# A change to a kernel

A Trainium2 kernel in raw Bass. Each change is traced through the code before it is run; then its result is given, and at the end why.

## The inputs

The reference program's inputs, by name, type and shape:

~~~text
x: float32 [2, 256, 128]
ctx_1024: float32 [2, 512, 128]
mask_BxSxS2_bk1: bool [2, 256, 512]
L0_attn_ln1_g: float32 [128]
L0_attn_ln1_b: float32 [128]
L0_attn_ln_g: float32 [128]
L0_attn_ln_b: float32 [128]
L0_attn_w1_w: float32 [128, 128]
L0_attn_w1_b: float32 [128]
L0_attn_v1_w: float32 [128, 128]
L0_attn_v1_b: float32 [128]
L0_attn_w2_w: float32 [128, 128]
L0_attn_w2_b: float32 [128]
L0_attn_conv_w: float32 [128, 1, 3]
L0_attn_dt_w: float32 [128, 128]
L0_attn_dt_b: float32 [128]
L0_attn_Bp_w: float32 [128, 16]
L0_attn_Bp_b: float32 [16]
L0_attn_Cp_w: float32 [128, 16]
L0_attn_Cp_b: float32 [16]
L0_attn_A_log: float32 [128, 16]
L0_attn_D_p: float32 [128]
L0_attn_ln2_g: float32 [128]
L0_attn_ln2_b: float32 [128]
L0_attn_ff1_w: float32 [128, 384]
L0_attn_ff1_b: float32 [384]
L0_attn_ff2_w: float32 [384, 128]
L0_attn_ff2_b: float32 [128]
L0_xattn_cos: float32 [512, 32]
L0_xattn_sin: float32 [512, 32]
L0_xattn_ln_lat_g: float32 [128]
L0_xattn_ln_lat_b: float32 [128]
L0_xattn_ln_ctx_g: float32 [128]
L0_xattn_ln_ctx_b: float32 [128]
L0_xattn_Wq: float32 [128, 1024]
L0_xattn_Wkv: float32 [128, 2048]
L0_xattn_Wo: float32 [1024, 128]
L0_xattn_bo: float32 [128]
L0_ffn_router_w: float32 [8, 128]
L0_ffn_expert_w1: float32 [8, 512, 128]
L0_ffn_expert_w2: float32 [8, 128, 512]
L1_attn_Wd_q_w: float32 [128, 64]
L1_attn_Wd_q_b: float32 [64]
L1_attn_Wu_q_w: float32 [64, 128]
L1_attn_Wu_q_b: float32 [128]
L1_attn_Wq_r_w: float32 [64, 128]
L1_attn_Wq_r_b: float32 [128]
L1_attn_Wk_r_w: float32 [128, 128]
L1_attn_Wk_r_b: float32 [128]
L1_attn_Wd_kv_w: float32 [128, 64]
L1_attn_Wd_kv_b: float32 [64]
L1_attn_Wu_k_w: float32 [64, 128]
L1_attn_Wu_k_b: float32 [128]
L1_attn_Wu_v_w: float32 [64, 128]
L1_attn_Wu_v_b: float32 [128]
L1_attn_Wo_w: float32 [128, 128]
L1_attn_Wo_b: float32 [128]
L1_xattn_Wq: float32 [128, 16, 8]
L1_xattn_bq: float32 [16, 8]
L1_xattn_Wk: float32 [128, 16, 8]
L1_xattn_bk: float32 [16, 8]
L1_xattn_Wv: float32 [128, 16, 8]
L1_xattn_bv: float32 [16, 8]
L1_xattn_Wo: float32 [16, 8, 128]
L1_xattn_bo: float32 [128]
L1_ffn_gate_w: float32 [32, 128]
L1_ffn_e_bias: float32 [32]
L1_ffn_up_w: float32 [32, 64, 128]
L1_ffn_down_w: float32 [32, 128, 64]
L1_ffn_shared_up_w: float32 [256, 128]
L1_ffn_shared_down_w: float32 [128, 256]
~~~

## The kernel

This version passes the check below. Parts that the changes do not touch are left out, as marked.

~~~python
from contextlib import ExitStack
import numpy as np
from concourse import mybir
P = 128
D = 128
B, T = 2, 256
N = B * T
NJ = N // P
CS = 512
NC_TILES = B * CS // P
STATE = 16
GD = P // STATE
NG = D // GD
H = 16
DH0 = 64
DH = 8
NPAIR = H // 2
# ... lines 18 to 20 left out
E0, F0 = 8, 512 // P
E1, I1 = 32, 64
C1 = E1 * I1 // P
# ... lines 24 to 41 left out
NORMS = ("ln1", "ln", "ctx", "ln2", "post0", "lat", "post1", "post2", "post3", "post4", "post5")
def program(nc, a, out):
    f32, bf16, u8 = mybir.dt.float32, mybir.dt.bfloat16, mybir.dt.uint8
    ALU, ACT, AX = mybir.AluOpType, mybir.ActivationFunctionType, mybir.AxisListType
    ctx = ExitStack()
    with ctx:
        def sb(name, shape, dt=f32):
            return ctx.enter_context(nc.sbuf_tensor(name, shape, dt))
        def sem(name):
            return ctx.enter_context(nc.semaphore(name))
# ... lines 52 to 73 left out
        w_x1 = sb("w_x1", [P, 4, D])
# ... lines 75 to 81 left out
        attn_w = region("attn_w", 5 * 8 * P)
        w_x0 = attn_w(0, [P, NPAIR, 5, P])
# ... lines 84 to 89 left out
        v1 = {L: late(at, [P, nt, (H + 1) * 2 * DH])
              for L, nt, at in (("x", NC_TILES, 4096), ("a", NJ, 4096 + NC_TILES * (H + 1) * 2 * DH))}
        v1_all = late(4096, [P, (NC_TILES + NJ) * (H + 1) * 2 * DH])
# ... lines 93 to 96 left out
        def v(name, i=0, rows=P):
            at = VEC[name][0] + i
            return vec[0:rows, at:at + 1]
        def rv4(name):
            return rowv[:, ROWV.index(name):ROWV.index(name) + 1, :].broadcast_to([P, NJ, D])
        x = sb("x", [P, NJ, D])
        x2 = sb("x2", [P, NJ, D])
        resid = sb("resid", [P, NJ, D])
        summed = sb("summed", [P, NJ, D])
        normed = sb("normed", [P, NJ, D])
        stats = sb("stats", [P, NC_TILES, 6])
        meanvar = sb("meanvar", [P, len(NORMS), NC_TILES, 2])
        rstd = sb("rstd", [P, len(NORMS), NC_TILES])
        vareps = sb("vareps", [P, NC_TILES])
        neghalf = sb("neghalf", [P, NC_TILES])
# ... lines 112 to 115 left out
        x1p = mid(0, [P, B, T + 2])
# ... lines 117 to 129 left out
        ctx_r = region("ctx_r", 3 * 1024)
        rope0 = ctx_r(0, [P, 2, CS])
        cxnT = ctx_r(1024, [P, B * CS])
# ... lines 133 to 139 stand in the diff
        qT0 = big1(4096, [P, 2, N])
        ex = big1(5120, [P, 3, 1024])
        v0 = mid(0, [P, 2, NC_TILES, 2, DH0])
# ... lines 143 to 145 left out
        rden = sb("rden", [P, NJ, H])
        aoT = big2(4096, [P, NPAIR, N])
        sc0 = sb("sc0", [P, NJ, 2 * E0])
        top0 = sb("top0", [P, NJ, 8])
        pick0 = sb("pick0", [P, NJ, 8])
        mark0 = sb("mark0", [P, NJ, 2 * E0])
        g0 = sb("g0", [P, 4, NJ, E0])
        den0 = sb("den0", [P, 2, NJ])
        eh0 = big1(0, [P, 2, F0, N])
        ks = {"a": big2(0, [P, H, N], bf16), "x": big1(0, [P, H, B * CS], bf16)}
        kxf = big2(4096, [P, B * CS])
        kxr = big2(4096 + B * CS, [P, B * CS])
# ... lines 158 to 162 left out
        og = mid(3840, [P, H // 4, N])
        mx = {"a": sb("mx_a", [P, NJ, H]), "x": sb("mx_x", [P, NJ, H])}
        ao1 = x2[:, :, :].rearrange("p j (h d) -> p j h d", h=H)
        aoT1 = w_mix[:, 0:NJ, :].rearrange("p a b -> p (a b)")
        mq8 = mid(0, [P, NJ, CS], u8)
        mk8 = mid(512, [P, B, CS // P, T], u8)
        mq = big2(7168, [P, NJ, CS], bf16)
        mk = sel(0, [P, B, CS // P, T], bf16)
# ... lines 171 to 177 left out
        hh = big2(0, [P, C1, N])
        hsh = big1(0, [P, SH, N])
        ps = ctx.enter_context(nc.psum_tensor("ps", [P, 8, 512], f32))
        scr = {k: nc.dram_tensor(f"parts_{k}", [P, PARTS, w], bf16, kind="Internal").ap()
               for k, w in (("qa", N), ("ka", N), ("qx", N), ("kx", B * CS))}
        ld = {k: sem(f"loaded_{k}") for k in (
            "x", "vec", "rowv", "ident", "mix", "sel", "cx", "cxT", "ff", "rope0", "x0", "e0", "a1",
            "x1", "mask", "e1", "ones_a", "ones_x")}
        norm_var = sem("norm_var")
        norm_rstd = sem("norm_rstd")
        norm_out = sem("norm_out")
        consts = sem("consts")
        dve_own, act_own, pool_own = sem("dve_own"), sem("act_own"), sem("pool_own")
        S = {k: sem(k) for k in (
            "xmT_ps", "xmT", "w1_ps", "v1_ps", "x1p_done", "conv_done", "xc_done", "gate_done",
            "dt_ps", "z_done", "BC_ps", "BC_done", "negA", "lg_done", "delta_parts", "dx_parts",
            "spread_d", "spread_x", "dA_done", "dBx_done", "scan_done", "hC_done", "y_ps",
            "yv_done", "mo_ps", "res_ready", "x2_done", "hT_ps", "hT", "ff_ps", "ff_act", "ff2_ps",
            "cxnT_ps", "cxnT_done", "latT_ps", "latT",
            "k0_ps", "k0_mul", "k0_done", "q0_ps", "q0_done", "v0_ps", "v0_done", "s0_ps", "e0_exp",
            "e0_clip", "e0_used", "e0_sum", "e0_tot", "o0_ps", "o0_norm", "y0_ps",
            "xT_ps", "xT_done", "r0_ps", "r0_max", "r0_exp", "up0_ps", "up0_act", "dn0_ps",
            "dn0_acc", "stored",
            "cdown_ps", "cdown_done", "qa_ps", "qa_done", "va_ps", "va_done", "qx_ps", "qx_done",
            "kx_ps", "kx_done", "vx_ps", "vx_done", "mask_done",
            "g1_ps", "g1_exp", "cmb_done", "cmbT_ps", "cms_done", "up1_ps", "relu_done", "cb_ps",
            "h1_done", "sq_even", "sq_odd", "y1_ps", "rope_signed", "ones")}
        for L in "ax":
            for k in ("q_parts", "k_parts", "q_scr", "k_scr", "q_stack", "k_stack", "smax_ps",
# ... lines 207 to 212 stand in the diff
                count[0] += 1
                ins.then_inc(chain, 1)
                eng.wait_ge(chain, count[0])
            return link
        ORDER = [4 * (s % 4) + s // 4 for s in range(NG)]
        NX = {"a": NORMS.index("post2"), "x": NORMS.index("post3")}
        KEYS = {"a": T, "x": CS}
# ... lines 220 to 236 left out
        block = ctx.enter_context(nc.Block())
        def stack(eng, L, which, pieces):
            s = f"{L}_{which}"
            eng.wait_ge(S[f"{s}_scr"], 16)
            dst = qs if which == "q" else ks[L]
            for c in pieces:
                part = c // PARTS if which == "q" else c % PARTS
                eng.dma_start(dst[DH * c:DH * c + DH, :, :],
                              scr[which + L][:, part, :].rearrange("(h d) t -> d h t", d=DH)
                              ).then_inc(S[f"{s}_stack"], 16)
        @block.sync
        def _(sp):
# ... lines 249 to 257 left out
            sp.dma_start(w_x1[:], a["w_x1"]).then_inc(ld["x1"], 16)
            sp.dma_start(rope0[:], a["rope0"]).then_inc(ld["rope0"], 16)
            sp.dma_start(w_x0[:], a["w_x0"]).then_inc(ld["x0"], 16)
# ... lines 261 to 270 left out
            def park(L, which):
                s = f"{L}_{which}"
                sp.wait_ge(S[f"{s}_parts"], 1)
                sp.dma_start(scr[which + L], parts1[which + L]).then_inc(S[f"{s}_scr"], 16)
            def spread_max(L):
                for k in range(NB):
                    b, h0 = k // 2, HB * (k % 2)
                    sp.wait_ge(S[f"{L}_nm_done"], k + 1)
# ... lines 279 to 288 stand in the diff
            sp.dma_start(w_dn1, a["w_dn1"]).then_inc(ld["e1"], 16)
# ... lines 290 to 300 stand in the diff
            stack(sp, "x", "q", range(0, 5))
# ... lines 302 to 308 stand in the diff
        def _(pool):
            link = own(pool, pool_own)
            nc.gpsimd.memset(neghalf[:], -0.5).then_inc(consts, 1)
# ... lines 312 to 318 left out
            def root(name):
                k = NORMS.index(name)
                nt = NC_TILES if name == "ctx" else NJ
                pool.wait_ge(norm_var, k + 1)
                link(nc.gpsimd.tensor_scalar(vareps[:, 0:nt], meanvar[:, k, 0:nt, 1], EPS, None,
                                             ALU.add))
                nc.gpsimd.tensor_tensor(rstd[:, k, 0:nt], vareps[:, 0:nt], neghalf[:, 0:nt],
# ... lines 326 to 328 left out
            root("ln")
            root("ctx")
# ... lines 331 to 333 left out
            for s in range(NG):
# ... lines 335 to 339 left out
                nc.gpsimd.tensor_tensor(hC[:, s % 8, :], hs[:, s % 4, :], Cn[:],
                                        ALU.mult).then_inc(S["hC_done"], 1)
            root("ln2")
# ... lines 343 to 345 left out
            def rotated0(c, b):
                n = B * c + b
# ... lines 348 to 350 left out
                nc.gpsimd.tensor_tensor(kT0[:, c % 2, b * CS:(b + 1) * CS], kt1[:, n % 2, :],
                                        kt2[:, n % 2, :], ALU.add).then_inc(S["k0_done"], 1)
            for b in range(B):
                rotated0(0, b)
            root("post0")
# ... lines 356 to 362 stand in the diff
                b, s = divmod(u, 2)
                pool.wait_ge(S["e0_clip"], n + 1)
                if n >= 2:
# ... lines 366 to 376 left out
                if u < 2 and 2 <= c + 1 < NPAIR:
                    rotated0(c + 1, u)
            root("post1")
            link(nc.gpsimd.memset(sel1, -FAR))
# ... lines 381 to 390 stand in the diff
                pool.wait_ge(S["relu_done"], m + 1)
                nc.gpsimd.tensor_tensor(hidden(m), rl[:, m % 4, :], rl[:, m % 4, :],
                                        ALU.mult).then_inc(S["sq_odd"], 1)
            root("post5")
        @block.scalar
        def _(act):
            link = own(act, act_own)
            def to_cols(dst, bank, ready, done, scale=None, bias=None, n=1):
                act.wait_ge(S[ready], n)
                if scale is None:
                    nc.scalar.activation(dst, ps[:, bank, :], ACT.Copy).then_inc(S[done], 1)
                else:
                    nc.scalar.activation(dst, ps[:, bank, :], ACT.Identity, scale=scale,
                                         bias=bias).then_inc(S[done], 1)
            act.wait_ge(ld["vec"], 16)
            to_cols(xT[:], 0, "xmT_ps", "xmT", v("ln_g"), v("ln_b"))
            act.wait_ge(S["w1_ps"], 1)
            act.wait_ge(consts, 7)
            nc.scalar.activation(x1p[:, :, 1:T + 1], ps[:, 1, :].rearrange("p (b t) -> p b t", b=B),
                                 ACT.Identity, bias=v("w1_b")).then_inc(S["x1p_done"], 1)
            act.wait_ge(S["v1_ps"], 1)
            nc.scalar.activation(gate[:], ps[:, 2, :], ACT.Silu, bias=v("v1_b")
# ... lines 413 to 421 left out
            nc.scalar.activation(dtmp[:, 2, :], dtmp[:, 1, :], ACT.Ln, bias=1.0
                                 ).then_inc(S["lg_done"], 1)
            act.wait_ge(S["BC_ps"], 1)
            nc.scalar.activation(Bn[:], ps[:, 4, :], ACT.Identity, bias=v("Bp_b")
                                 ).then_inc(S["BC_done"], 1)
            nc.scalar.activation(Cn[:], ps[:, 5, :], ACT.Identity, bias=v("Cp_b")
# ... lines 428 to 435 left out
            for i in range(2):
                to_cols(cxnT[:, i * 512:(i + 1) * 512], 6 + i, "cxnT_ps", "cxnT_done",
                        v("ctx_g"), v("ctx_b"), i + 1)
            def evac0(c, kind):
# ... lines 440 to 445 left out
                elif kind in ("v0", "v1"):
# ... lines 447 to 450 left out
                    elif c == 0:
# ... lines 452 to 455 left out
                    ).then_inc(S["v0_done"], 1)
            for kind in ("v0", "v1"):
                evac0(0, kind)
            to_cols(xT[:], 0, "hT_ps", "hT", v("ln2_g"), v("ln2_b"))
            for c in range(FF):
                act.wait_ge(S["ff_ps"], c + 1)
                nc.scalar.activation(ffh[:, c, :], ps[:, 1 + c, :], ACT.Gelu, bias=v("ff1_b", c)
# ... lines 463 to 465 left out
            to_cols(xT[:], 0, "latT_ps", "latT", v("lat_g"), v("lat_b"))
            evac0(0, "q")
            for c in range(NPAIR):
                for u in range(4):
# ... lines 470 to 475 left out
                                         ps[:, 2 * (n % 2):2 * (n % 2) + 2, :], ACT.Exp
                                         ).then_inc(S["e0_exp"], 1)
                    if c < NPAIR - 1:
# ... lines 479 to 484 stand in the diff
            for e in range(E0):
                for c in range(F0):
                    n = F0 * e + c
                    act.wait_ge(S["up0_ps"], n + 1)
                    if e >= 2:
# ... lines 490 to 499 stand in the diff
                nc.scalar.activation(cq[:, i, :], ps[0:64, 1 + i, :], ACT.Identity,
                                     bias=v(name, rows=64)).then_inc(S["cdown_done"], 1)
            def attend(L):
                nk = KEYS[L] // P
                scale = 1.0 / float(np.sqrt(np.float32(H + 64 + 64))) if L == "a" else 1.0
                for n in range(B * (H // 4) * nk):
# ... lines 506 to 513 left out
            stack(act, "a", "q", range(5, 9))
            stack(act, "a", "k", range(5, 9))
            attend("a")
            to_cols(xT[:], 0, "xT_ps", "xT_done", n=3)
            stack(act, "x", "q", range(5, 9))
            attend("x")
            to_cols(xT[:], 0, "xT_ps", "xT_done", n=4)
# ... lines 521 to 523 left out
            for m in range(SH + C1):
# ... lines 525 to 534 left out
        def _(dve):
            link = own(dve, dve_own)
            def layernorm(name, src, dst, meanwhile=None):
                k = NORMS.index(name)
                nt = src.shape[1]
                for j in range(nt):
                    ins = nc.vector.bn_stats(stats[:, j, :], src[:, j, :])
                link(ins)
                for j in range(nt):
                    ins = nc.vector.bn_aggr(meanvar[:, k, j, :], stats[:, j, :])
                ins.then_inc(norm_var, 1)
                dve.wait_ge(norm_var, k + 1)
                if meanwhile:
# ... lines 548 to 557 stand in the diff
                link(nc.vector.tensor_copy(parts[1], rest))
                nc.vector.tensor_tensor(parts[2], rest, parts[1], ALU.subtract).then_inc(done, 1)
            dve.wait_ge(ld["x"], 16)
            layernorm("ln1", x[:], normed)
            dve.wait_ge(ld["rowv"], 16)
            link(nc.vector.tensor_tensor(normed[:], normed[:], rv4("ln1_g"), ALU.mult))
            link(nc.vector.tensor_tensor(summed[:], normed[:], rv4("ln1_b"), ALU.add))
            layernorm("ln", summed[:], normed)
            dve.wait_ge(ld["cx"], 16)
            layernorm("ctx", cx, cx)
            dve.wait_ge(ld["vec"], 16)
            dve.wait_ge(S["x1p_done"], 1)
            cv3 = cv[:, :, :].rearrange("p i (b t) -> p i b t", b=B)
            link(nc.vector.tensor_scalar(cv3[:, 0], x1p[:, :, 0:T], v("conv", 0), None, ALU.mult))
            link(nc.vector.scalar_tensor_tensor(cv3[:, 1], x1p[:, :, 1:T + 1], v("conv", 1),
                                                cv3[:, 0], ALU.mult, ALU.add))
            nc.vector.scalar_tensor_tensor(cv3[:, 0], x1p[:, :, 2:T + 2], v("conv", 2), cv3[:, 1],
                                           ALU.mult, ALU.add).then_inc(S["conv_done"], 1)
# ... lines 576 to 582 left out
            split(dl[:, 0, :], [dparts[:, 0, i, :] for i in range(3)], dtmp[:, 0, :],
                  S["delta_parts"])
            dve.wait_ge(S["xc_done"], 1)
            link(nc.vector.tensor_tensor(dl[:, 1, :], dl[:, 0, :], xc[:], ALU.mult))
            split(dl[:, 1, :], [dparts[:, 1, i, :] for i in range(3)], dtmp[:, 1, :], S["dx_parts"])
            dve.wait_ge(S["BC_done"], 1)
            for s in range(NG):
# ... lines 590 to 592 left out
                nc.vector.tensor_tensor(dBx[:, s % 2, :], ps[:, 2 + s % 2, :], Bn[:],
                                        ALU.mult).then_inc(S["dBx_done"], 1)
# ... lines 595 to 617 left out
            nc.vector.tensor_scalar(rope0[:, 1, :], rope0[:, 1, :], v("rope_sign"), None,
                                    ALU.mult).then_inc(S["rope_signed"], 1)
            dve.wait_ge(S["rope_signed"], 1)
            def rotary(c, b):
                n = B * c + b
                for i, dst in enumerate((kt1, kt2)):
# ... lines 624 to 626 left out
                    nc.vector.tensor_tensor(dst[:, n % 2, :], ps[:, 6 + i, :], rope0[:, i, :],
                                            ALU.mult).then_inc(S["k0_mul"], 1)
# ... lines 629 to 636 left out
            def normed0(c, b):
                dve.wait_ge(S["o0_ps"], 2 * c + b + 1)
                dst = aoT[:, c, b * T:(b + 1) * T]
                link(nc.vector.reciprocal(dst, ps[:, 4 + b, T:2 * T]))
                nc.vector.tensor_tensor(dst, ps[:, 4 + b, 0:T], dst, ALU.mult
                                        ).then_inc(S["o0_norm"], 1)
# ... lines 643 to 657 left out
            normed0(NPAIR - 1, 1)
            add_and_norm(6, "y0_ps", 1, 3, "post1")
            dve.wait_ge(S["r0_ps"], 1)
            dve.wait_ge(consts, 7)
            link(nc.vector.tensor_copy(sc0[:, :, 0:E0], ps[:, 4, 0:NJ * E0].rearrange(
                "p (j e) -> p j e", j=NJ)))
            for j in range(NJ):
                ins = nc.vector.max(top0[:, j, :], sc0[:, j, 0:E0])
# ... lines 666 to 670 left out
            nc.vector.tensor_tensor(g0[:, 0], sc0[:, :, 0:E0],
                                    top0[:, :, 0:1].broadcast_to([P, NJ, E0]), ALU.subtract
# ... lines 673 to 675 left out
            link(nc.vector.scalar_tensor_tensor(g0[:, 2], mark0[:, :, 0:E0], 0.5 * FAR, g0[:, 1],
                                                ALU.is_ge, ALU.mult))
            link(nc.vector.tensor_reduce(den0[:, 0, :], g0[:, 2], AX.X, ALU.add))
            link(nc.vector.reciprocal(den0[:, 1, :], den0[:, 0, :]))
            link(nc.vector.tensor_tensor(
                g0[:, 3], g0[:, 2],
                den0[:, 1, :].rearrange("p (j o) -> p j o", o=1).broadcast_to([P, NJ, E0]), ALU.mult))
            for e in range(E0):
                dve.wait_ge(S["dn0_ps"], e + 1)
                if e:
                    dve.wait_ge(S["dn0_acc"], e)
                for j in range(NJ):
                    ins = nc.vector.scalar_tensor_tensor(
                        summed[:, j, :], ps[:, 5 + e % 2, j * D:(j + 1) * D], g0[:, 3, j, e:e + 1],
                        summed[:, j, :] if e else x[:, j, :], ALU.mult, ALU.add)
                ins.then_inc(S["dn0_acc"], 1)
                if e == 0:
                    dve.wait_ge(ld["mask"], 48)
# ... lines 694 to 699 stand in the diff
                return v1[L][:, :, 0:H * 2 * DH].rearrange("p j (h w) -> p j h w", h=H)[:, :, :, 0:DH]
            def rotated(i, biases, dst, done):
                dve.wait_ge(S["qa_ps"], i + 1)
                cos = rope1[:, 0:1, :].broadcast_to([P, B, T])
                sin = rope1[:, 1:2, :].broadcast_to([P, B, T])
                by_b = lambda t: t.rearrange("p (b t) -> p b t", b=B)
                nc.vector.scalar_tensor_tensor(by_b(dtmp[:, 0, :]), by_b(ps[:, 4, :]), v(biases[1]),
                                               cos, ALU.add, ALU.mult)
                link(nc.vector.scalar_tensor_tensor(by_b(dtmp[:, 1, :]), by_b(ps[:, 5, :]),
                                                    v(biases[2]), sin, ALU.add, ALU.mult))
                link(nc.vector.scalar_tensor_tensor(dtmp[:, 2, :], ps[:, 3, :], v(biases[0]),
                                                    dtmp[:, 0, :], ALU.add, ALU.add))
                nc.vector.tensor_tensor(dst, dtmp[:, 2, :], dtmp[:, 1, :], ALU.add).then_inc(done, 1)
                dve.wait_ge(done, i + 1)
            dve.wait_ge(S["ones"], 1)
            for i in range(2):
# ... lines 716 to 726 stand in the diff
            rotated(1, ("Wu_k_b", "Wk_r_b", "Wk_s_b"), qf[:, 1, :], S["qa_done"])
            split(qf[:, 1, :], [parts1["ka"][:, i, :] for i in range(3)], cv[:, 1, :], S["a_k_parts"])
            dve.wait_ge(S["va_ps"], 1)
            nc.vector.tensor_tensor(
                values_of("a"), ps[:, 6, :].rearrange("p (j h d) -> p j h d", j=NJ, h=H),
                rv4("Wu_v_b").rearrange("p j (h d) -> p j h d", h=H), ALU.add
            ).then_inc(S["va_done"], 1)
            def row_max(L, m, k, i):
# ... lines 735 to 737 left out
                bank = row_bank(L, m)
                dve.wait_ge(S[f"{L}_smax_ps"], m + 1)
                dst = mx[L][:, 2 * b + q, h:h + heads]
                if L == "x":
                    nc.vector.tensor_tensor_reduce(ps[:, bank, :], ps[:, bank, :],
                                                   mq[:, 2 * b + q, :], 1.0, -FAR, ALU.add, ALU.max,
                                                   dst).then_inc(S[f"{L}_redmax"], 1)
                else:
                    nc.vector.tensor_reduce(
                        dst, ps[:, bank, :].rearrange("p (h k) -> p h k", h=heads), AX.X, ALU.max
                    ).then_inc(S[f"{L}_redmax"], 1)
            def minus_max(L, k):
# ... lines 750 to 753 left out
                link(nc.vector.tensor_scalar(nm[:, m, 0, :], ps[0:HB, MT_BANK[k], 0:T], -1.0, None,
                                             ALU.mult))
                split(nm[:, m, 0, :], [nmp[:, m, i, :] for i in range(3)],
                      nm[:, m, 1, :], S[f"{L}_nm_done"])
            def attend(L, factor):
# ... lines 759 to 764 left out
                for n in range(B * 4 * nk):
# ... lines 766 to 822 left out
            for j in range(NJ):
                ins = nc.vector.tensor_tensor(
                    sel1[:, 0, j, 0:E1].rearrange("p (g i) -> p g i", i=4), sc[:, j],
                    best[:, j, :].rearrange("p (g o) -> p g o", o=1).broadcast_to([P, 8, 4]),
                    ALU.mult)
# ... lines 828 to 836 left out
            link(nc.vector.scalar_tensor_tensor(lg1[:, 0], sel1[:, 1, :, 0:E1], 0.5 * FAR, lg1[:, 2],
                                                ALU.is_ge, ALU.mult))
# ... lines 839 to 841 left out
            link(nc.vector.tensor_tensor(
                lg1[:, 1], lg1[:, 0],
                den0[:, 1, :].rearrange("p (j o) -> p j o", o=1).broadcast_to([P, NJ, E1]),
                ALU.mult))
            nc.vector.tensor_scalar(cmb[:], lg1[:, 1], 2.5, None, ALU.mult).then_inc(S["cmb_done"], 1)
            dve.wait_ge(S["cmbT_ps"], 1)
            link(nc.vector.tensor_copy(cmp_[:, 0, :], ps[0:E1, 4, :]))
            link(nc.vector.tensor_tensor(cmf[:, 1, :], ps[0:E1, 4, :], cmp_[:, 0, :], ALU.subtract))
            link(nc.vector.tensor_copy(cmp_[:, 1, :], cmf[:, 1, :]))
            link(nc.vector.tensor_tensor(cmp_[:, 2, :], cmf[:, 1, :], cmp_[:, 1, :], ALU.subtract))
# ... lines 852 to 854 left out
            for c in range(C1):
# ... lines 856 to 859 left out
                nc.vector.tensor_tensor(hh[:, c, :], ps[:, 5 + c % 2, :], hh[:, c, :],
                                        ALU.mult).then_inc(S["h1_done"], 1)
            dve.wait_ge(S["y1_ps"], 1)
            link(nc.vector.tensor_tensor(flat(summed), ps[:, 7, :], flat(x), ALU.add))
            layernorm("post5", summed[:], normed)
        @block.tensor
# ... lines 866 to 873 stand in the diff
                for j in range(NJ):
                    for c, (lhs, rhs) in enumerate(zip(cols, w)):
                        ins = mm(ps[:, bank, j * D:(j + 1) * D], lhs[:, j * P:(j + 1) * P], rhs,
# ... lines 877 to 889 stand in the diff
            mm(ps[:, 3, :], w_mix[:, 2, :], xc[:]).then_inc(S["dt_ps"], 1)
            mm(ps[:, 4, :], w_mix[:, 3, :], xc[:])
            mm(ps[:, 5, :], w_mix[:, 4, :], xc[:]).then_inc(S["BC_ps"], 1)
# ... lines 893 to 895 left out
            def y_of(s0):
# ... lines 897 to 899 left out
                for q in range(4):
                    ins = mm(ps[32 * q:32 * q + 32, 4, :], sel_y[:, s0 // 4, :],
                             hC[:, (s0 + q) % 8, :], s0 == 0, s0 == NG - 4)
                ins.then_inc(S["y_ps"], 1)
            for s, g in enumerate(ORDER):
                if s >= 2:
                    pe.wait_ge(S["dA_done"], s - 1)
                for i in range(PARTS):
                    ins = mm(ps[:, s % 2, :], sel_g[:, g, :], dparts[:, 0, i, :], i == 0,
# ... lines 909 to 914 left out
                for i in range(PARTS):
                    ins = mm(ps[:, 2 + s % 2, :], sel_g[:, g, :], dparts[:, 1, i, :], i == 0,
# ... lines 917 to 920 left out
            def project0(c, step):
                if step < 2:
                    n = B * c + step
                    for i in range(2):
# ... lines 925 to 931 stand in the diff
                           ).then_inc(S["k0_ps"], 1)
                elif step == 2:
                    pe.wait_ge(S["k0_mul"], 2 * (B * c + 1) + 2)
                    mm(ps[:, 6, :], w_x0[:, c, 3, :], xT[:]).then_inc(S["q0_ps"], 1)
# ... lines 936 to 939 left out
            def values0(c, i):
                for k in range(4):
                    t = 4 * i + k
                    ins = mm(ps[:, 7 - i, k * P:(k + 1) * P], cxnT[:, t * P:(t + 1) * P],
                             w_x0[:, c, 2, :])
# ... lines 945 to 947 left out
            for i in range(B):
                values0(0, i)
            y_of(NG - 4)
# ... lines 951 to 958 stand in the diff
                mm(ps[:, 1 + c, :], w_ff[:, c, :], xT[:]).then_inc(S["ff_ps"], 1)
            project0(0, 1)
            pe.wait_ge(S["ff_act"], FF)
            to_rows(4, [ffh[:, c, :] for c in range(FF)], [w_ff[:, FF + c, :] for c in range(FF)],
                    "ff2_ps")
            def logits0(n):
# ... lines 965 to 968 left out
                for r in range(2):
                    for k in range(2):
                        at = b * CS + (2 * s + k) * P
                        ins = mm(ps[:, 2 * (n % 2) + r, k * T:(k + 1) * T],
# ... lines 973 to 975 left out
            def mix0(n):
# ... lines 977 to 979 left out
                if s == 0 and c:
                    pe.wait_ge(S["o0_norm"], 2 * (c - 1) + b + 1)
                for k in range(2):
                    for r in range(2):
                        e = ex[:, n % 3, r * 512 + k * T:r * 512 + (k + 1) * T]
# ... lines 985 to 990 stand in the diff
                    ins = mm(ps[64 * r:64 * r + 64, 4 + b, T:2 * T], ones0,
                             etot[:, b, r * T:(r + 1) * T], False, True, True)
                ins.then_inc(S["o0_ps"], 1)
            pe.wait_ge(S["k0_mul"], 4)
# ... lines 995 to 1002 stand in the diff
            pe.wait_ge(S["k0_done"], 2)
            pe.wait_ge(S["q0_done"], 1)
            pe.wait_ge(consts, 7)
            logits0(0)
            for n in range(4 * NPAIR):
                c, u = divmod(n, 4)
                if 2 <= c + 1 < NPAIR:
                    project0(c + 1, u)
# ... lines 1011 to 1016 stand in the diff
                    logits0(n + 1)
                if u == 0:
                    pe.wait_ge(S["v0_done"], 2 * (c + 1))
                mix0(n)
                if u == 2:
                    denominators0(c, 0)
# ... lines 1023 to 1035 stand in the diff
            def up0(e):
                for c in range(F0):
                    n = F0 * e + c
                    if n >= 3:
                        pe.wait_ge(S["up0_act"], n - 2)
                    mm(ps[:, n % 3, :], w_up0[:, e, c * P:(c + 1) * P], xT[:]
                       ).then_inc(S["up0_ps"], 1)
            up0(0)
            for e in range(E0):
                if e + 1 < E0:
                    up0(e + 1)
                pe.wait_ge(S["up0_act"], F0 * (e + 1))
                if e >= 2:
# ... lines 1049 to 1069 stand in the diff
                mm(ps[0:64, 1 + i, :], w_a1[:, 64 * i:64 * i + 64], xT[:]).then_inc(S["cdown_ps"], 1)
            pe.wait_ge(S["cdown_done"], 1)
            pe.wait_ge(S["vx_done"], 2)
            for i in range(3):
                ins = mm(ps[:, 3 + i, :], w_u1[:, i, :], cq[:, 0, :])
            ins.then_inc(S["qa_ps"], 1)
            pe.wait_ge(S["cdown_done"], 2)
            for j in range(NJ):
                ins = mm(ps[:, 6, j * D:(j + 1) * D], cq[:, 1, j * P:(j + 1) * P], w_u1[:, 4, :])
            ins.then_inc(S["va_ps"], 1)
            pe.wait_ge(S["qa_done"], 1)
            mm(ps[:, 3, :], w_u1[:, 3, :], cq[:, 1, :])
            mm(ps[:, 4, :], w_a1[:, 128:256], xT[:])
            mm(ps[:, 5, :], w_a1[:, 256:384], xT[:]).then_inc(S["qa_ps"], 1)
            def attend(L):
# ... lines 1085 to 1088 left out
                def rows(m, k, i):
# ... lines 1090 to 1093 left out
                    bank = row_bank(L, m)
                    if m >= 4:
                        pe.wait_ge(S[f"{L}_redmax"], m - (1 if bank >= 6 else 3))
                    if bank == 7:
                        pe.wait_ge(S[f"{L}_nm_done"], k)
                    for h in range(heads):
                        ins = mm(ps[:, bank, h * KEYS[L]:(h + 1) * KEYS[L]],
# ... lines 1101 to 1110 left out
                def logits(n):
# ... lines 1112 to 1117 left out
                    for r in range(2):
                        bank = 2 * (n % 2) + r
# ... lines 1120 to 1129 left out
                def values(n):
# ... lines 1131 to 1137 left out
                    for r in range(4):
                        ins = mm(ps[32 * r:32 * r + 32, 4 + i % 2, 0:T],
# ... lines 1140 to 1143 left out
                total = B * 4 * nk
# ... lines 1145 to 1172 left out
                ins.then_inc(S[f"{L}_aT_ps"], 1)
                pe.wait_ge(S[f"{L}_aT_done"], 1)
                w_o = w_a1[:, 384:512] if L == "a" else w_x1[:, 3, :]
# ... lines 1176 to 1190 stand in the diff
                ins = mm(ps[:, 1, j * E1:(j + 1) * E1], xT[:, j * P:(j + 1) * P], w_g1[:])
            ins.then_inc(S["g1_ps"], 1)
            def up1(m):
# ... lines 1194 to 1198 left out
                mm(ps[:, UP1[m % 4], :], w, xT[:]).then_inc(S["up1_ps"], 1)
            def down1(m):
                w = w_sh[:, SH + m, :] if m < SH else w_dn1[:, m - SH, :]
                for j in range(NJ):
                    ins = mm(ps[:, 7, j * D:(j + 1) * D], hidden(m)[:, j * P:(j + 1) * P], w,
                             m == j == 0, m == SH + C1 - 1 and j == NJ - 1, True)
# ... lines 1205 to 1212 left out
            for m in range(EARLY, SH + C1):
# ... lines 1214 to 1219 left out
            for c in range(C1 + 1):
                if c < C1:
                    if c >= 2:
                        pe.wait_ge(S["h1_done"], c - 1)
                    mm(ps[:, 5 + c % 2, :], sel_e[:, c, :], cms[:]).then_inc(S["cb_ps"], 1)
# ... lines 1225 to 1319 left out
~~~

## The check

Each version is built for the chip and then run in the instruction-level simulator with its race detector on. The run must end, and the outputs must be finite and agree with the reference within bounds. A version can fail by a data race, a semaphore race, a deadlock, NaN or inf, wrong values, a read of memory that it has not written, or a refusal by the build. The simulator fills memory that was never written with NaN and refuses most reads of bytes that still belong to an earlier tile.

## Change 1, to the kernel above

~~~diff
--- before.py
+++ after.py
@@ -133,7 +133,7 @@
         cx = ctx_r(2048, [P, NC_TILES, D])
         parts1 = {"qa": ctx_r(0, [P, PARTS, N], bf16), "ka": ctx_r(768, [P, PARTS, N], bf16),
                   "qx": ctx_r(0, [P, PARTS, N], bf16), "kx": ctx_r(1536, [P, PARTS, B * CS], bf16)}
-        cxT = attn_w(2 * C1 * P, [P, B * CS])
+        cxT = ctx_r(2048, [P, B * CS])
         kT0 = big1(0, [P, 2, B * CS])
         kt1 = big1(2048, [P, 2, CS])
         kt2 = big1(3072, [P, 2, CS])
@@ -207,6 +207,9 @@
                       "redmax", "mT_ps", "nm_done", "nm_stack0", "nm_stack1", "s_ps", "e_exp", "e_used", "o_sb",
                       "oT_ps", "o_norm", "aT_ps", "aT_done", "y_ps"):
                 S[f"{L}_{k}"] = sem(f"{L}_{k}")
+        def normed_tiles(name, j=None):
+            tiles = [NC_TILES if n == "ctx" else NJ for n in NORMS[:NORMS.index(name) + 1]]
+            return sum(tiles) if j is None else sum(tiles[:-1]) + j + 1
         def own(eng, chain):
             count = [0]
             def link(ins):
@@ -279,10 +282,11 @@
                     for i in range(PARTS):
                         sp.dma_start(qs[STACK + i:STACK + i + 1, h0:h0 + HB, b * T:(b + 1) * T],
                                      nmp[:, k % 2, i, :]).then_inc(S[f"{L}_nm_stack{k % 2}"], 16)
+            sp.wait_ge(S["cxnT_ps"], 2)
+            sp.dma_start(cxT, a["cxT"]).then_inc(ld["cxT"], 16)
             sp.wait_ge(S["y0_ps"], 1)
             sp.dma_start(mq8, a["mq8"]).then_inc(ld["mask"], 16)
             sp.dma_start(mk8, a["mk8"]).then_inc(ld["mask"], 16)
-            sp.dma_start(cxT, a["cxT"]).then_inc(ld["cxT"], 16)
             sp.dma_start(ks["a"][STACK:STACK + PARTS, :, :], a["ones"][:, :, 0:N]
                          ).then_inc(ld["ones_a"], 16)
             sp.dma_start(w_up1, a["w_up1"]).then_inc(ld["e1"], 16)
@@ -290,11 +294,11 @@
             sp.wait_ge(S["dn0_ps"], E0)
             sp.dma_start(ks["x"][STACK:STACK + PARTS, :, :], a["ones"]).then_inc(ld["ones_x"], 16)
             park("x", "k")
+            stack(sp, "x", "k", range(0, 9))
             park("a", "q")
             stack(sp, "a", "q", range(0, 5))
             park("a", "k")
             stack(sp, "a", "k", range(0, 5))
-            stack(sp, "x", "k", range(0, 9))
             spread_max("a")
             sp.wait_ge(S["a_s_ps"], B * (H // 4) * (T // P))
             park("x", "q")
@@ -302,7 +306,7 @@
             spread_max("x")
             sp.wait_ge(S["x_s_ps"], B * (H // 4) * (CS // P))
             sp.dma_start(sel_e, a["sel_e"]).then_inc(ld["e1"], 16)
-            sp.wait_ge(norm_out, len(NORMS))
+            sp.wait_ge(norm_out, normed_tiles(NORMS[-1]))
             sp.dma_start(out, normed[:]).then_inc(S["stored"], 16)
             sp.wait_ge(S["stored"], 16)
         @block.gpsimd
@@ -356,7 +360,7 @@
             root("lat")
             for b in range(B):
                 rotated0(1, b)
-            pool.wait_ge(norm_out, NORMS.index("post0") + 1)
+            pool.wait_ge(norm_out, normed_tiles("post0"))
             nc.gpsimd.tensor_tensor(resid[:], x[:], rv4("bo0"), ALU.add).then_inc(S["res_ready"], 1)
             for n in range(4 * NPAIR):
                 c, u = divmod(n, 4)
@@ -381,10 +385,10 @@
             pool.wait_ge(S["dn0_ps"], E0)
             nc.gpsimd.memset(v1_all, 1.0).then_inc(S["ones"], 1)
             root("post2")
-            pool.wait_ge(norm_out, NORMS.index("post2") + 1)
+            pool.wait_ge(norm_out, normed_tiles("post2"))
             nc.gpsimd.tensor_tensor(resid[:], x[:], rv4("Wo_b"), ALU.add).then_inc(S["res_ready"], 1)
             root("post3")
-            pool.wait_ge(norm_out, NORMS.index("post3") + 1)
+            pool.wait_ge(norm_out, normed_tiles("post3"))
             nc.gpsimd.tensor_tensor(resid[:], x[:], rv4("bo1"), ALU.add).then_inc(S["res_ready"], 1)
             root("post4")
             for m in range(1, SH + C1, 2):
@@ -479,6 +483,10 @@
                         for kind in ((), ("q",), ("v0",), ("v1",))[u]:
                             if kind == "q" or c:
                                 evac0(c + 1, kind)
+            for i in range(2):
+                act.wait_ge(S["kx_ps"], i + 1)
+                nc.scalar.activation(kxf[:, i * 512:(i + 1) * 512], ps[:, 4 + i, :], ACT.Identity,
+                                     bias=v("bk")).then_inc(S["kx_done"], 1)
             to_cols(xT[:], 0, "xT_ps", "xT_done")
             act.wait_ge(S["r0_max"], 1)
             nc.scalar.activation(g0[:, 1], g0[:, 0], ACT.Exp).then_inc(S["r0_exp"], 1)
@@ -490,10 +498,6 @@
                         act.wait_ge(S["dn0_ps"], e - 1)
                     nc.scalar.activation(eh0[:, e % 2, c, :], ps[:, n % 3, :], ACT.Gelu
                                          ).then_inc(S["up0_act"], 1)
-            for i in range(2):
-                act.wait_ge(S["kx_ps"], i + 1)
-                nc.scalar.activation(kxf[:, i * 512:(i + 1) * 512], ps[:, 3 + i, :], ACT.Identity,
-                                     bias=v("bk")).then_inc(S["kx_done"], 1)
             to_cols(xT[:], 0, "xT_ps", "xT_done", n=2)
             for i, name in enumerate(("Wd_q_b", "Wd_kv_b")):
                 act.wait_ge(S["cdown_ps"], i + 1)
@@ -548,10 +552,10 @@
                     meanwhile()
                 dve.wait_ge(norm_rstd, k + 1)
                 for j in range(nt):
-                    ins = nc.vector.tensor_scalar(dst[:, j, :], src[:, j, :], meanvar[:, k, j, 0:1],
-                                                  rstd[:, k, j:j + 1], ALU.subtract, ALU.mult)
-                ins.then_inc(norm_out, 1)
-                dve.wait_ge(norm_out, k + 1)
+                    nc.vector.tensor_scalar(dst[:, j, :], src[:, j, :], meanvar[:, k, j, 0:1],
+                                            rstd[:, k, j:j + 1], ALU.subtract, ALU.mult
+                                            ).then_inc(norm_out, 1)
+                dve.wait_ge(norm_out, normed_tiles(name))
             def split(src, parts, rest, done):
                 link(nc.vector.tensor_copy(parts[0], src))
                 link(nc.vector.tensor_tensor(rest, src, parts[0], ALU.subtract))
@@ -694,6 +698,10 @@
                     nc.vector.tensor_scalar(mq[:], mq8[:], -BIG, None, ALU.mult
                                             ).then_inc(S["mask_done"], 1)
                     nc.vector.tensor_copy(mk[:], mk8[:]).then_inc(S["mask_done"], 1)
+                if e == 1:
+                    dve.wait_ge(S["kx_done"], 2)
+                    dve.wait_ge(S["vx_ps"], 2)
+                    split(kxf, [parts1["kx"][:, i, :] for i in range(3)], kxr, S["x_k_parts"])
             dve.wait_ge(S["dn0_acc"], E0)
             layernorm("post2", summed[:], x)
             def values_of(L):
@@ -716,11 +724,9 @@
                 dve.wait_ge(S["vx_ps"], i + 1)
                 nc.vector.tensor_tensor(
                     values_of("x")[:, 4 * i:4 * i + 4],
-                    ps[:, 7 - 2 * i, :].rearrange("p (j h d) -> p j h d", j=4, h=H),
+                    ps[:, 7 - 4 * i, :].rearrange("p (j h d) -> p j h d", j=4, h=H),
                     rv4("bv").rearrange("p j (h d) -> p j h d", h=H), ALU.add
                 ).then_inc(S["vx_done"], 1)
-            dve.wait_ge(S["kx_done"], 2)
-            split(kxf, [parts1["kx"][:, i, :] for i in range(3)], kxr, S["x_k_parts"])
             dve.wait_ge(ld["a1"], 48)
             rotated(0, ("Wu_q_b", "Wq_r_b", "Wq_s_b"), qf[:, 0, :], S["qa_done"])
             split(qf[:, 0, :], [parts1["qa"][:, i, :] for i in range(3)], cv[:, 0, :], S["a_q_parts"])
@@ -866,8 +872,10 @@
         def _(pe):
             def mm(o, lhsT, rhs, start=True, stop=True, shared=False):
                 return nc.tensor.matmul(o, lhsT, rhs, start=start, stop=stop, skip_group_check=shared)
-            def to_cols(bank, src, done):
+            def to_cols(bank, src, done, norm=None):
                 for j in range(NJ):
+                    if norm:
+                        pe.wait_ge(norm_out, normed_tiles(norm, j))
                     ins = nc.tensor.transpose(ps[:, bank, j * P:(j + 1) * P], src[:, j, :], ident[:])
                 ins.then_inc(S[done], 1)
             def to_rows(bank, cols, w, done):
@@ -877,13 +885,12 @@
                                  c == 0, c == len(w) - 1)
                 ins.then_inc(S[done], 1)
             pe.wait_ge(ld["ident"], 16)
-            pe.wait_ge(norm_out, NORMS.index("ln") + 1)
-            to_cols(0, normed, "xmT_ps")
+            to_cols(0, normed, "xmT_ps", "ln")
             pe.wait_ge(ld["mix"], 16)
             pe.wait_ge(S["xmT"], 1)
             mm(ps[:, 1, :], w_mix[:, 0, :], xT[:]).then_inc(S["w1_ps"], 1)
             mm(ps[:, 2, :], w_mix[:, 1, :], xT[:]).then_inc(S["v1_ps"], 1)
-            pe.wait_ge(norm_out, NORMS.index("ctx") + 1)
+            pe.wait_ge(norm_out, normed_tiles("ctx"))
             for i in range(2):
                 to_cols(6 + i, cx[:, 4 * i:4 * i + 4, :], "cxnT_ps")
             pe.wait_ge(S["xc_done"], 1)
@@ -925,7 +932,7 @@
                         if n:
                             pe.wait_ge(S["k0_mul"], 2 * (n - 1) + i + 1)
                         if step == 0:
-                            pe.wait_ge(S["v0_done"], 2 * max(c, 1) if c != 1 else 4)
+                            pe.wait_ge(S["v0_done"], 2 * (c if c >= 2 else c + 1))
                             if c >= 2:
                                 pe.wait_ge(S["q0_done"], c)
                         mm(ps[:, 6 + i, :], w_x0[:, c, i, :], cxnT[:, step * CS:(step + 1) * CS]
@@ -951,8 +958,7 @@
             pe.wait_ge(S["yv_done"], 1)
             to_rows(5, [cv[:, 1, :]], [w_mix[:, 5, :]], "mo_ps")
             project0(0, 0)
-            pe.wait_ge(norm_out, NORMS.index("ln2") + 1)
-            to_cols(0, normed, "hT_ps")
+            to_cols(0, normed, "hT_ps", "ln2")
             pe.wait_ge(ld["ff"], 16)
             pe.wait_ge(S["hT"], 1)
             for c in range(FF):
@@ -985,6 +991,12 @@
                         ins = mm(ps[64 * r:64 * r + 64, 4 + b, 0:T],
                                  v0[:, c % 2, 4 * b + 2 * s + k, r, :], e, s == k == 0, False, True)
                 ins.then_inc(S["e0_used"], 1)
+            def output0(c):
+                pe.wait_ge(S["o0_norm"], 2 * (c + 1))
+                for j in range(NJ):
+                    ins = mm(ps[:, 6, j * D:(j + 1) * D], aoT[:, c, j * P:(j + 1) * P],
+                             w_x0[:, c, 4, :], c == j == 0, c == NPAIR - 1 and j == NJ - 1, True)
+                return ins
             def denominators0(c, b):
                 pe.wait_ge(S["e0_tot"], 2 * c + b + 1)
                 for r in range(2):
@@ -995,8 +1007,7 @@
             for i in range(B):
                 values0(1, i)
             project0(1, 0)
-            pe.wait_ge(norm_out, NORMS.index("lat") + 1)
-            to_cols(0, normed, "latT_ps")
+            to_cols(0, normed, "latT_ps", "lat")
             project0(1, 1)
             pe.wait_ge(S["latT"], 1)
             mm(ps[:, 3, :], w_x0[:, 0, 3, :], xT[:]).then_inc(S["q0_ps"], 1)
@@ -1011,6 +1022,9 @@
                 elif n == 2:
                     pe.wait_ge(S["k0_mul"], 8)
                     mm(ps[:, 6, :], w_x0[:, 1, 3, :], xT[:]).then_inc(S["q0_ps"], 1)
+                elif c + 1 == NPAIR:
+                    for i in range(2 * u, min(2 * u + 2, NPAIR - 1)):
+                        output0(i)
                 if n + 1 < 4 * NPAIR:
                     if u == 3:
                         pe.wait_ge(S["k0_done"], 2 * (c + 2))
@@ -1023,13 +1037,22 @@
                 if u == 0 and c:
                     denominators0(c - 1, 1)
             denominators0(NPAIR - 1, 1)
-            pe.wait_ge(S["o0_norm"], 2 * NPAIR)
-            to_rows(6, [aoT[:, c, :] for c in range(NPAIR)], [w_x0[:, c, 4, :] for c in range(NPAIR)],
-                    "y0_ps")
-            pe.wait_ge(norm_out, NORMS.index("post1") + 1)
-            to_cols(0, x, "xT_ps")
+            output0(NPAIR - 1).then_inc(S["y0_ps"], 1)
+            pe.wait_ge(ld["x1"], 16)
+            pe.wait_ge(ld["cxT"], 16)
+            for i in range(2):
+                mm(ps[:, 4 + i, :], w_x1[:, 1, :], cxT[:, i * 512:(i + 1) * 512]
+                   ).then_inc(S["kx_ps"], 1)
+            for i in range(2):
+                for k in range(4):
+                    t = 4 * i + k
+                    ins = mm(ps[:, 7 - 4 * i, k * P:(k + 1) * P], cxT[:, t * P:(t + 1) * P],
+                             w_x1[:, 2, :])
+                ins.then_inc(S["vx_ps"], 1)
+            to_cols(0, x, "xT_ps", "post1")
             pe.wait_ge(ld["e0"], 48)
             pe.wait_ge(S["xT_done"], 1)
+            pe.wait_ge(S["kx_done"], 2)
             for j in range(NJ):
                 ins = mm(ps[:, 4, j * E0:(j + 1) * E0], xT[:, j * P:(j + 1) * P], w_r0[:])
             ins.then_inc(S["r0_ps"], 1)
@@ -1049,21 +1072,7 @@
                     pe.wait_ge(S["dn0_acc"], e - 1)
                 to_rows(5 + e % 2, [eh0[:, e % 2, c, :] for c in range(F0)],
                         [w_dn0[:, e, c, :] for c in range(F0)], "dn0_ps")
-            pe.wait_ge(ld["x1"], 16)
-            pe.wait_ge(ld["cxT"], 16)
-            for i in range(2):
-                mm(ps[:, 3 + i, :], w_x1[:, 1, :], cxT[:, i * 512:(i + 1) * 512]
-                   ).then_inc(S["kx_ps"], 1)
-            for i in range(2):
-                if i:
-                    pe.wait_ge(S["dn0_acc"], E0 - 1)
-                for k in range(4):
-                    t = 4 * i + k
-                    ins = mm(ps[:, 7 - 2 * i, k * P:(k + 1) * P], cxT[:, t * P:(t + 1) * P],
-                             w_x1[:, 2, :])
-                ins.then_inc(S["vx_ps"], 1)
-            pe.wait_ge(norm_out, NORMS.index("post2") + 1)
-            to_cols(0, x, "xT_ps")
+            to_cols(0, x, "xT_ps", "post2")
             pe.wait_ge(ld["a1"], 48)
             pe.wait_ge(S["xT_done"], 2)
             for i in range(2):
@@ -1176,15 +1185,13 @@
                 to_rows(7, [aoT1], [w_o], f"{L}_y_ps")
             pe.wait_ge(S["va_done"], 1)
             attend("a")
-            pe.wait_ge(norm_out, NORMS.index("post3") + 1)
-            to_cols(0, x, "xT_ps")
+            to_cols(0, x, "xT_ps", "post3")
             pe.wait_ge(S["xT_done"], 3)
             mm(ps[:, 4, :], w_x1[:, 0, :], xT[:]).then_inc(S["qx_ps"], 1)
             pe.wait_ge(S["mask_done"], 2)
             pe.wait_ge(S["vx_done"], 2)
             attend("x")
-            pe.wait_ge(norm_out, NORMS.index("post4") + 1)
-            to_cols(0, x, "xT_ps")
+            to_cols(0, x, "xT_ps", "post4")
             pe.wait_ge(ld["e1"], 96)
             pe.wait_ge(S["xT_done"], 4)
             for j in range(NJ):
~~~

### Trace

1. The hunks in order.
 - `cxT` moves to `ctx_r(2048)`.
 - `normed_tiles` turns `norm_out` into a tile count.
 - SP loads `cxT` after `cxnT_ps` reaches 2 and stacks x/k earlier. Its final wait is recounted.
 - Pool waits are recounted.
 - ACT evacuates `kxf` earlier, from banks 4 and 5.
 - DVE increments `norm_out` per tile, splits `kxf` at e == 1, and reads vx from banks 7 and 3.
 - PE `to_cols` waits per tile, and the `v0_done` expression in `project0` is rewritten.
 - `output0` accumulates the output projection into bank 6 during the last pair.
 - kx/vx matmuls move ahead of the post1 transpose, with a new `kx_done` wait, and the old block is removed.

2. `cxT` takes words 2048..3071 of `ctx_r`, exactly the bytes of `cx` (8*128 = 1024 words). Could the DMA overwrite `cx` while it is read? PE reads `cx` in two `to_cols(6 + i, ...)` calls, each incrementing `cxnT_ps`; SP waits for 2. DVE wrote `cx` before those transposes, through `norm_out`. The load is ordered, and PE waits on `ld["cxT"]` for 16 before reading.

3. `parts1["kx"]` covers words 1536..3071 (3*1024*2 bytes = 1536 words), so it overlaps `cxT` and the upper half of `cxnT`. The new split is preceded by `kx_done` 2 and `vx_ps` 2. The last vx matmul is the last read of `cxT`. The `cxnT` matmuls come earlier on PE, and the Trainium skill's TensorE page has matmuls completing in program order. This closes.

4. `kxf` is words 4096..5119 of big2 and `kxr` 5120..6143, both inside `aoT` (4096..8191). ACT writes `kxf` after `kx_ps`, which follows `output0(7)` on PE, so every read of `aoT` is complete. DVE's writes of `aoT` precede through `o0_norm` 16. `mq` begins at 7168 and `ks["a"]` ends at 4096. No overlap.

5. Tile counts: eleven norms, ten of 4 tiles and one of 8, total 48. `normed_tiles("ln", 0)` = 4+0+1 = 5 and `normed_tiles("ln", 3)` = 8. DVE is the only incrementer and runs its FIFO in order, and the end-of-norm wait equals the total so far. With per-tile waits PE reads tile j while DVE writes tile j+1, which are different bytes. Closed.

6. SP's x/k stack now precedes `park("a", "q")`. It writes `ks["x"]`, big1 words 0..8191, after `dn0_ps` 8, so the `eh0` reads are over. `x_k_parts` comes from DVE at e == 1, where the added waits are `kx_done` and `vx_ps`; PE issues both matmul groups before the expert loop and ACT evacuates before the xT copy. No cycle appears. The DMA of `cxT` is waited for by PE after `y0_ps`, and SP issues it before its `y0_ps` wait, so no cycle there either.

7. The `v0_done` expression: c = 0 gives 2, c = 1 gives 4, c >= 2 gives 2c, before and after alike.

8. Banks for the moved kx/vx. Banks 4 and 5 held the pair outputs, and `output0(7)` waits `o0_norm` 16. Bank 7 was last evacuated under `v0_done` 16, waited at n = 28. Bank 3 held logits of n = 31, whose exponentials precede `mix0(31)`'s data. Router bank 4 and expert bank 5 are then guarded by `kx_done` 2. Bank 3 is untouched by up0 (banks 0..2) and dn0 (5 and 6), and `vx_done` 2 precedes its reuse. Closed.

9. `output0` in bank 6. `start` is set only for c = j = 0, so it clears the bank's bits once; the other columns overwrite and then accumulate, and later pairs add. The arithmetic is right. Who used bank 6 last? At c = 6, u = 3 (n = 27) the second values of pair 7 are computed: `values0` writes `ps[:, 7 - i, ...]`, so i = 1 is in bank 6. ACT must copy that bank to `v0` before it is overwritten.

10. ACT's order near the end of c = 6: exp(26), `evac0(7, "v0")`, exp(27), `evac0(7, "v1")`. The evacuation of i = 1 is last and makes `v0_done` 16. The body of `evac0` is left out in part, but its two kinds and the two `v0_done` counts per pair match i = 0 and 1.

11. PE's order: iteration 27 issues pair 7's second values, `logits0(28)` and `mix0(27)`. Iteration 28 has c = 7 and u = 0, so `elif c + 1 == NPAIR` runs `output0(0)` and `output0(1)`. Their only wait is `pe.wait_ge(S["o0_norm"], 2 * (c + 1))`, values 2 and 4, met many iterations earlier. Then comes `logits0(29)`, and only then `if u == 0: pe.wait_ge(S["v0_done"], 2 * (c + 1))`, which is 16. The wait that protects bank 6 stands after the write.

12. Does anything earlier order it indirectly? `mix0(27)` consumes exp(27), which ACT issues before `evac0(7, "v1")`, so it proves nothing about that copy. The `k0_done` 16 wait at u = 3 concerns Pool and DVE work on keys. The q evacuation of pair 7 comes after exp(25), earlier still. `v0_done` was last waited for pair 7's keys at 14, and at u == 0 of c = 6 also at 14. The left-out waits of `logits0` and `mix0` (965-968, 977-979) serve logits 28 and mix 27, which do not need pair 7's values. In the old code bank 6 was rewritten only after `o0_norm` 16, itself downstream of the 16 wait, so the old order was safe.

13. So TensorE's `output0(0)` write to bank 6 and ScalarE's read of bank 6 are unordered. The Trainium skill's PSUM page makes two engines on one bank and quadrant at once a collision, and if the write wins, pair 7's values are lost as well.

14. Remaining place: `output0(i)` at c = 7 covers i = 0,1 / 2,3 / 4,5 / 6. For i = 6 at u = 3 it waits `o0_norm` 14; `denominators0(6, 1)` was issued at n = 28, so that is reachable. No deadlock.

15. Weighing: addresses, counts and deadlock checks close; the one open access is `output0(0)` into bank 6 ahead of the `v0_done` 16 wait. It rests on "v1" reading bank 6, which the pattern `7 - i` supports. The forecast is a data race on PSUM bank 6 between PE and ACT, at the start of the last pair.

Verdict before the run: it fails with a data race (chance of passing: 12 in 100).

### Result

The version failed with a data race.

~~~text
PsumBankConflict: PSUM bank conflict (core 0): Activation READ(ps) and the earlier PE WRITE(ps) both use PSUM bank 6, partitions 0-31, and nothing orders them: the earlier instruction is PE instruction #516 and engine Activation is only synchronized with PE instructions through #506.
Prior Instruction I-3083 :  PE Matmult out=[dt.float32@ps_set+3200:[[4096, 128], [1, 128]]] in=[dt.float32@attn_w_set+512:[[5120, 128], [1, 128]], dt.float32@big2_set+4224:[[8192, 128], [1, 128]]] start_tensor_calc=False stop_tensor_calc=False tile_size=(128, 128) tile_position=(0, 0) 
Current Instruction I-741 : ACT Activation wait:S[e0_used]>=24 out=[dt.float32@mid_set+1536:[[6144, 128], [1, 512]]] in=[dt.float32@ps_set+3072:[[4096, 128], [1, 512]], 0, 1, 0] func=ActivationFunctionType.Copy  update:S[v0_done]++1
~~~

## Trying a fix

Steps 11 and 13 found it. PE #516 writes `ps_set+3200` from `attn_w_set+512` and `big2_set+4224`: `output0(0)`, j = 1. ACT I-741 reads `ps_set+3072` into `mid_set+1536`, pair 7's second values. A repair can bring the `v0_done` 16 wait before `output0(0)`.

~~~diff
--- before.py
+++ after.py
@@ -1024,4 +1024,5 @@
                     mm(ps[:, 6, :], w_x0[:, 1, 3, :], xT[:]).then_inc(S["q0_ps"], 1)
                 elif c + 1 == NPAIR:
+                    pe.wait_ge(S["v0_done"], 2 * NPAIR)
                     for i in range(2 * u, min(2 * u + 2, NPAIR - 1)):
                         output0(i)
~~~

`v0_done` 16 follows ACT's last copy out of bank 6, so `output0(0)` comes after it. That copy waits for `e0_used` 24, reached at `mix0(23)`, and stands behind exp(27), whose logits were issued in iteration 26; neither needs `logits0(29)`, so no deadlock is expected. Later waits for 16 pass at once. The remaining risk is a second fault, hidden so far, in the moved x/k work or the tile counts, some of whose surroundings are left out. Chance of passing: 85 in 100.

The patched version passed the check.

The run confirms that bank 6 was the fault the check met; it was not run on a chip. The patch cures it: `output0(0)` now follows `v0_done` 16, and the early accumulation stays. It gives up letting `logits0(29)` be issued before that wait. The repeats at u = 1 to 3 add nothing. The wait could also stand inside `output0`, for c = 0. The pass tests the moved x/k work and tile counts together, not each hunk alone.

## Why change 1 failed

A PE write to a PSUM bank must be ordered after the earlier accesses, by another engine, to the quadrants of that bank that it writes. `o0_norm` covers the operand `aoT`, not the bank. Before the change the whole projection stood after `o0_norm` 16, downstream of the `v0_done` 16 wait.

The Trainium skill's PSUM page says that a PE write and a ScalarE read of one bank and quadrant at the same time raise an error and mostly give the reader wrong data. Values overwritten before the copy would be lost as well.

The trace in hindsight. The trace's forecast was right. Steps 9 to 12 decided it. The message confirms that the "v1" copy reads bank 6, which had rested on left-out lines of `evac0`.

Step 8 gives no reason for "Bank 7 was last evacuated under `v0_done` 16, waited at n = 28": `project0` and `rotary` also use banks 6 and 7, so the values copy is the last use only if pair 7's keys came earlier. They did, at n = 24 and 25.

The pass of the patched version leaves the closed doubts over `cxT`, `kxf` and tile counts without a simulator objection. Step 12 also leaned on left-out waits of `logits0` and `mix0`; the message bears its conclusion out.

To carry over. When accumulation into a PSUM bank is moved earlier, find the last access that another engine makes to the same bank and quadrants before it, and check that the first new write is ordered after that access, by a direct wait or through a chain of waits. A wait for the new operands covers it only if it is itself downstream of that access.
